# A change to a kernel

A Trainium2 kernel in raw Bass. Each change is traced through the code before it is run; then its result is given, and at the end why.

## The inputs

From the reference program:

~~~python
kernel_name = 'mk_hybrid_d1_jaxref_r4_53d7ef'
~~~

The reference program's inputs, by name, type and shape:

~~~text
L0_attn_a_X: float32 [2, 2048, 256]
L0_attn_a_ln1_w: float32 [2, 256]
L0_attn_a_ln1_b: float32 [2, 256]
L0_attn_a_ln2_w: float32 [2, 256]
L0_attn_a_ln2_b: float32 [2, 256]
L0_attn_a_WQ: float32 [2, 8, 256, 32]
L0_attn_a_WK: float32 [2, 8, 256, 32]
L0_attn_a_WV: float32 [2, 8, 256, 32]
L0_attn_a_gn_w: float32 [2, 256]
L0_attn_a_gn_b: float32 [2, 256]
L0_attn_a_WG: float32 [2, 256, 256]
L0_attn_a_WO: float32 [2, 256, 256]
L0_attn_a_ffn_w1: float32 [2, 256, 1024]
L0_attn_a_ffn_b1: float32 [2, 1024]
L0_attn_a_ffn_w2: float32 [2, 1024, 256]
L0_attn_a_ffn_b2: float32 [2, 256]
L0_attn_b_Wq: float32 [256, 256]
L0_attn_b_Wk: float32 [64, 256]
L0_attn_b_Wv: float32 [64, 256]
L0_attn_b_Wo: float32 [256, 256]
L0_attn_b_q_gain: float32 [16]
L0_attn_b_pair_mix: float32 [8, 2, 2]
L0_ffn_w_up: float32 [1024, 256]
L0_ffn_w_down: float32 [256, 1024]
~~~

## The kernel

This version passes the check below. Parts that the changes do not touch are left out, as marked.

~~~python
from contextlib import ExitStack
import numpy as np
import concourse.bass as bass
from concourse import mybir
F32 = mybir.dt.float32
F32R = mybir.dt.float32r
BF16 = mybir.dt.bfloat16
ALU = mybir.AluOpType
ACT = mybir.ActivationFunctionType
AX = mybir.AxisListType
P = 128
D = 256
# ... lines 13 to 15 left out
B, S = 2, 2048
L = 2
T = B * S
NT = T // P
TB = 4
NB = NT // TB
BT = TB * P
EPS = 1e-5
def at_least(eng, sem, value):
    if isinstance(value, int) and value <= 0:
        return
    eng.wait_ge(sem, value)
def apart(eng, waited):
    eng.sem_inc(waited, 1)
def skewed(eng, body, n, first=1, last=1):
# ... lines 31 to 39 left out
def live(idx, total):
    return not isinstance(idx, int) or 0 <= idx < total
def high_half(nc, job):
    src, hi, _ = job
    return nc.scalar.activation(hi, src, ACT.Copy)
def low_half(nc, job):
    src, hi, lo = job
# ... lines 47 to 49 left out
def last_block(b):
    return isinstance(b, int) and b == NB
# ... lines 52 to 55 left out
def at_start(idx):
    return isinstance(idx, int) and idx == 0
def ffn(nc, name, X, ident, lane, *, up, down, norm=None, hidden_bias=None, out_bias=None,
# ... lines 59 to 62 left out
    with ExitStack() as c:
        def sb(n, shape, dt=F32):
            return c.enter_context(nc.sbuf_tensor(f"{name}_{n}", shape, dt))
# ... lines 66 to 102 left out
        yp = [[bank(f"yp{k}{s}") for s in range(2)] for k in range(2)]
# ... lines 104 to 139 left out
        y_full = sem("y_full")
# ... lines 141 to 177 left out
        def fresh(b):
            return live(b, TOTAL) and not (ready and at_start(b)) and not done(b - 1)
# ... lines 180 to 227 left out
        def _(pool):
# ... lines 229 to 247 left out
            def window_gain():
# ... lines 249 to 252 left out
                nc.gpsimd.tensor_scalar(gain[:, 0:WH], gain[:, 0:WH], WD ** -0.5, None, ALU.mult).then_inc(gain_set, 1)
            def first_head_scales():
# ... lines 255 to 260 left out
                nc.gpsimd.tensor_tensor(rms[:, 2, :], rms[:, 1, :], window["gain"][:, :], ALU.mult).then_inc(head_scaled, 1)
# ... lines 262 to 275 left out
            def scales(b, k):
# ... lines 277 to 283 left out
                nc.gpsimd.tensor_scalar(work[:, 0, :], mv[:, k, :, 1], EPS, None, ALU.add).then_inc(work_done, 1)
# ... lines 285 to 287 left out
            def squared_scales(b, k):
# ... lines 289 to 292 left out
                nc.gpsimd.tensor_scalar(work[:, 0, :], var, EPS, None, ALU.add).then_inc(work_done, 1)
# ... lines 294 to 301 left out
                nc.gpsimd.tensor_scalar(work[:, 0, :], work[:, 2, :], 1e-8, None, ALU.mult).then_inc(work_done, 1)
# ... lines 303 to 306 left out
            def plain_scale(b, k):
# ... lines 308 to 310 left out
                nc.gpsimd.tensor_scalar(work[:, 0, :], mv[:, k, :, 1], EPS, None, ALU.add).then_inc(work_done, 1)
# ... lines 312 to 325 left out
            def add_squares(b, m):
# ... lines 327 to 329 left out
                nc.gpsimd.tensor_tensor(h_sq[:, m, :], h_sq[:, m, :], h_sq[:, m + 1, :], ALU.add).then_inc(sq_added, 1)
            def rows_rms(b):
# ... lines 332 to 336 left out
                nc.gpsimd.tensor_scalar(rms[:, 1, :], rms[:, 0, :], 1e-8, None, ALU.add).then_inc(rms_work, 1)
# ... lines 338 to 388 left out
        def _(dve):
# ... lines 390 to 431 left out
            def residual(b, k):
# ... lines 433 to 436 left out
                for s in range(2):
                    dve.wait_ge(y_full, 2 * b + s + 1)
# ... lines 439 to 443 left out
                    for t in (2 * s, 2 * s + 1):
                        one = rows(b, t).rearrange("p o d -> p (o d)")
                        nc.vector.scalar_tensor_tensor(out=one, in0=yp[k][s][:, (t % 2) * D:(t % 2 + 1) * D],
                                                       scalar=inv_rms[:, k, t:t + 1], in1=one,
                                                       op0=ALU.mult, op1=ALU.add).then_inc(y_done, 1)
            def centre_values():
                vw = values.rearrange("p k (h d) -> p k h d", h=H)
                dve.wait_ge(prefetched, 16 * len(loads))
                nc.vector.tensor_reduce(v_sums[:, :, :], vw, axis=AX.X, op=ALU.add).then_inc(v_summed, 1)
# ... lines 453 to 465 left out
            def ternary_piece(k):
                j, cols = k // 8, slice(BT * (k // 2 % 4), BT * (k // 2 % 4 + 1))
                src, out = make_ternary[j]
# ... lines 469 to 476 left out
            def mix_weights(step):
                wo, mix, out_hi, out_lo = window["wo"], window["mix"], window["out_hi"], window["out_lo"]
                for a in range(2):
# ... lines 480 to 484 left out
                    if step == 1:
                        dve.wait_ge(mix_first, a + 1)
                        nc.vector.scalar_tensor_tensor(out=mixed[:, 1, a, :], in0=wo[:, 1, :],
                                                       scalar=mix[:, 1, a:a + 1], in1=mixed[:, 0, a, :],
                                                       op0=ALU.mult, op1=ALU.add).then_inc(mix_whole, 1)
# ... lines 490 to 496 left out
            def first_square_sums():
                dve.wait_ge(v_cleared, 1)
                dve.wait_ge(sq_done, 1)
                nc.vector.tensor_reduce(window["sq_sum"][:, :], window["sq"][:, :, :],
                                        axis=AX.X, op=ALU.add).then_inc(sq_sum_done, 1)
# ... lines 502 to 505 left out
            def first_rotate():
                dve.wait_ge(raw_done, 1)
                heads, hd, rot = WH + WKV, WD // 2, window["rot"]
                src = window["raw"][:, 0, 0:heads * WD].rearrange("p (h d) -> p h d", h=heads)
# ... lines 510 to 517 left out
            def first_pad():
                heads, rot = WH + WKV, window["rot"]
                dve.wait_ge(rot_done, 1)
                nc.vector.tensor_tensor(rot[:, 0, :, :], rot[:, 0, :, :], rot[:, 1, :, :], ALU.add).then_inc(rot_sum_done, 1)
# ... lines 522 to 599 left out
        def _(act):
            def hidden(b, m):
                act.wait_ge(h_full, MF * b + m + 1)
                at_least(act, h_ready, MF * b + m - R + 1)
                if m == R - 1:
                    at_least(act, y_full, 2 * b)
                else:
                    at_least(act, h_used, (MF - 1) * (b if m >= R else b - 1) + (m - R) % MF + 1)
                if ternary and m in (1, 3, 7):
                    at_least(act, pool_sq, POOL_SQ * b + (m == 7))
                fn = ACT.Gelu if ternary else ACT.Silu
                bias = 0.0 if ternary else hidden_bias[:, m:m + 1]
                nc.scalar.activation(h[:, m % R, :], hp[m % 2][:, :], fn, bias=bias)
                nc.scalar.activation(h_hi[:, m % R, :], hp[m % 2][:, :], fn, bias=bias).then_inc(h_read, 1)
# ... lines 614 to 643 left out
            def for_next_stage(g, m):
# ... lines 645 to 655 left out
                if g == 2 and m >= 4 and make_ternary:
# ... lines 657 to 661 left out
                    src = make_ternary[j][0][:, 2 * BT * half:2 * BT * (half + 1)]
# ... lines 663 to 689 left out
        def _(pe):
            up_passes = [(xt_hi, w) for w in up] + [(xt_lo, up[0])]
            down_passes = [(h_hi, w) for w in down] + [(h_lo, down[0])]
            def up_product(b, m, k):
                if m == 0:
                    pe.wait_ge(xt_ready, KD * (b + 1))
                at_least(pe, h_read, MF * b + m - 1)
                todo = [(j, x, w) for j in range(KD) for x, w in up_passes]
                for n, (j, x, w) in enumerate(todo):
                    last = nc.tensor.matmul(hp[m % 2][:, :], w[:, j, m * P:(m + 1) * P], x[:, k, j, :],
                                            start=(n == 0), stop=(n == len(todo) - 1))
                last.then_inc(h_full, 1)
            def down_product(b, m, k, between=None):
# ... lines 703 to 705 left out
                for t in range(TB):
# ... lines 707 to 714 left out
                    if m == MF - 1 and t % 2 == 1:
                        last.then_inc(y_full, 1)
# ... lines 717 to 753 left out
            def transpose_sums(b):
                pe.wait_ge(sums_moved, b + 1)
                nc.tensor.transpose(sqp[:, 0:P], sq_sums[:, :], ident[:, :]).then_inc(ms_full, 1)
# ... lines 757 to 772 left out
            def made_before():
                if ready:
                    pe.sem_inc(tp_full, KD * BEGUN)
                if begun:
                    pe.sem_inc(h_full, MF)
                    pe.sem_inc(h_used, MF - 1)
                    pe.sem_inc(y_full, 2)
# ... lines 780 to 810 left out
H, HD = 8, 32
HG = 4
NG = H // HG
CPB = S // BT
def retention_tables():
# ... lines 816 to 823 left out
    cos = np.stack([dup(np.cos(angle) * up), dup(np.cos(angle) / up)], 1)
    sin = np.stack([dup(np.sin(angle) * up), dup(np.sin(angle) / up)], 1)
    sin[..., 0::2] *= -1.0
    rotary = np.stack([cos, sin], 1).reshape(S // P, P, 2, 2, HD).transpose(1, 0, 2, 3, 4)
    gamma = 1.0 - np.exp(np.linspace(np.log(1.0 / 32), np.log(1.0 / 128), H))
    p = np.arange(P, dtype=np.float64)[:, None]
    decay = np.repeat(gamma, HD)[None, :] ** -p
    group_eps = EPS * gamma[None, :] ** (-2.0 * p)
    row = np.arange(P)
    carry = np.stack([dup(vec)[row % HD] * gamma[HG * j + row // HD] ** P for j in range(NG)], 1)
    own = row[:, None] // HD == row[None, :] // HD
    state = carry[:, :, None] * own[:, None, :]
    causal = (row[None, :] >= row[:, None]).astype(np.float64)
    return {k: np.ascontiguousarray(v, np.float32) for k, v in
            dict(rotary=rotary, decay=decay, group_eps=group_eps, carry=carry, state_decay=state,
                 causal=causal).items()}
def retention(nc, name, X, ident, lane, *, qkv, gate, out_w, norm, gn, rotary, decay, group_eps, carry, state_decay,
              causal, next_up, next_down, next_bias, scratch, loads=(), halves=(), next_norm=None, first=None):
    with ExitStack() as c:
        def sb(n, shape, dt=F32):
            return c.enter_context(nc.sbuf_tensor(f"{name}_{n}", shape, dt))
        def sem(n):
            return nc.alloc_semaphore(f"{name}_{n}")
        HT = 2 * P
        if first is not None:
            v_sums = sb("v_weight_sums", [P, KD, H])
            table_set = sb("table_set", [P, 1])
        stats = sb("stats", [P, TB, 6])
        work = sb("scale_work", [P, 2, 2, TB])
# ... lines 853 to 859 stand in the diff
        pr = sb("probs", [P, 2, HG, NG, P])
        state = sb("state", [P, B, 2, NG, P])
        own_state = sb("own_state", [P, B, NG, HD])
        state_in = sb("state_in", [P, NG, HD])
# ... lines 864 to 867 left out
        sums = sb("sums", [P, 2, 2 * H])
        rstd = sb("rstd", [P, 2 * H])
# ... lines 870 to 874 left out
        sc = c.enter_context(nc.psum_tensor(f"{name}_sc", [P, HG, BT], F32))
        yp, kv, back, vp = (sc[:, h, HT:2 * HT] for h in range(HG))
# ... lines 877 to 906 left out
        qk_done = sem("qk_done")
# ... lines 908 to 914 left out
        pr_done = sem("pr_done")
        kv_full = sem("kv_full")
        in_done = sem("in_done")
        state_done = sem("state_done")
        y_full = sem("y_full")
        y_moved = sem("y_moved")
# ... lines 921 to 936 left out
        NH = NT // 2
        AHEAD = 2 * TB
# ... lines 939 to 942 left out
        def rows(i, at, t, n=1):
# ... lines 944 to 946 left out
        def fresh(b):
            return live(b, TOTAL) and not (first is None and at_start(b))
# ... lines 949 to 968 left out
        def _(pool):
            nc.gpsimd.memset(minus_half[:, :], -0.5).then_inc(consts_set, 1)
            nc.gpsimd.memset(state[:, :, :, :, :], 0.0).then_inc(consts_set, 1)
# ... lines 972 to 978 left out
            def scales(b, at):
                pool.wait_ge(mv_done, b + 1)
                at_least(pool, xn_done, b - 1)
                par = at % 2
# ... lines 983 to 985 left out
                nc.gpsimd.tensor_scalar(work[:, 0, kinds - 1, :], var, EPS, None, ALU.add).then_inc(eps_added, 1)
# ... lines 987 to 995 left out
                nc.gpsimd.tensor_tensor(work[:, 1, 0:kinds, :],
                                        mv[:, par, :, 0].unsqueeze(1).to_broadcast([P, kinds, TB]),
                                        scale[:, par, 0, 0:kinds, :], ALU.mult).then_inc(scale_work, 1)
                pool.wait_ge(scale_work, 2 * b + 2)
                apart(pool, pool_waited)
                nc.gpsimd.tensor_scalar(scale[:, par, 1, 0:kinds, :], work[:, 1, 0:kinds, :], -1.0, None, ALU.mult
                                        ).then_inc(scale_done, 1)
            def first_scale(b):
                pool.wait_ge(mv_done, b + 1)
                apart(pool, pool_waited)
                nc.gpsimd.tensor_scalar(work[:, 0, 0, :], mv[:, b, :, 1], 1.0 if first is None else 1.0 + EPS,
                                        EPS if first is None else EPS * EPS, ALU.mult, ALU.add).then_inc(eps_added, 1)
# ... lines 1008 to 1010 left out
            def scale_in_place(b):
                apart(pool, pool_waited)
                nc.gpsimd.tensor_scalar(work[:, 0, 1, :], mv[:, b, :, 1], EPS, None, ALU.add).then_inc(eps_added, 1)
# ... lines 1014 to 1017 left out
                nc.gpsimd.tensor_tensor(work[:, 1, 1, :], mv[:, b, :, 0], scale[:, b, 0, 1, :], ALU.mult
# ... lines 1019 to 1021 left out
                nc.gpsimd.tensor_scalar(scale[:, b, 1, 1, :], work[:, 1, 1, :], -1.0, None, ALU.mult
                                        ).then_inc(scale_done, 1)
            def second_scale():
                kinds = 2 if first is not None else 1
                pool.wait_ge(mv_done, NB + 2)
                pool.wait_ge(scale_work, 2 * NB + 1)
                apart(pool, pool_waited)
                nc.gpsimd.tensor_scalar(work[:, 0, 0, :], mv[:, 1, :, 1], EPS, None, ALU.add).then_inc(eps_added, 1)
                pool.wait_ge(eps_added, kinds * (NB + 1) + 1)
                nc.gpsimd.tensor_tensor(next_scale[:, 1, :], work[:, 0, 0, :], minus_half[:, 0:TB], ALU.pow
# ... lines 1032 to 1040 stand in the diff
                nc.gpsimd.tensor_tensor(rstd[:, :], sums[:, 1, :], minus_half[:, :], ALU.pow).then_inc(rstd_done, 1)
                pool.wait_ge(rstd_done, q + 1)
                groups = y[:, at % 2, :, :].rearrange("p t (h d) -> p (t h) d", h=H)
                nc.gpsimd.tensor_tensor(groups, groups, rstd[:, :].unsqueeze(2).to_broadcast([P, 2 * H, HD]),
                                        ALU.mult).then_inc(yn_done, 1)
            def gated(q, at):
                pool.wait_ge(yt_read, q + 1)
                half = at % 2
                nc.gpsimd.tensor_tensor(yt[:, :, :], yt[:, :, :], gt[:, at // 2 % 2, :, HT * half:HT * (half + 1)],
                                        ALU.mult).then_inc(gy_done, 1)
            def body(i):
                for k in range(U):
                    n = U * i + k - AHEAD
                    if live(n, NT):
                        rotary_sum(n, k)
                    if k % TB == TB - 1 and fresh(2 * i + k // TB):
# ... lines 1057 to 1067 left out
                    at = (k - AHEAD - 4) // 2
                    if k % 2 == 0 and live(4 * i + at, NH):
                        group_rstd(4 * i + at, at)
                    at = (k - AHEAD - 5) // 2
# ... lines 1072 to 1075 left out
        def _(dve):
            def centre_values():
                vw = first["values"].rearrange("p k (h d) -> p k h d", h=H)
                dve.wait_ge(qkv_loaded, 16)
                nc.vector.tensor_reduce(v_sums[:, :, :], vw, axis=AX.X, op=ALU.add).then_inc(v_summed, 1)
                dve.wait_ge(v_summed, 1)
                for j in range(KD):
                    last = nc.vector.scalar_tensor_tensor(
                        out=vw[:, j, :, :], in0=v_sums[:, j, :].unsqueeze(2).to_broadcast([P, H, HD]),
                        scalar=-1.0 / HD, in1=vw[:, j, :, :], op0=ALU.mult, op1=ALU.add)
# ... lines 1086 to 1098 left out
            def statistics(b, i, at, t):
                if t == 0:
                    at_least(dve, mv_done, b)
                if first is not None and not last_block(b) and not after_last(b) and (t == 0 or at_start(b)):
# ... lines 1103 to 1112 left out
            def input_low(b, j, at):
                dve.wait_ge(xt_read, KD * b + j + 1)
                par = at % 2
                nc.vector.tensor_tensor(xt_lo[:, par, j, :], xt[:, j, :], xt_hi[:, par, j, :].bitcast(F32),
# ... lines 1117 to 1128 stand in the diff
                                                   ALU.mult)
                last.then_inc(qk_read, 1)
            def masked(n, at):
# ... lines 1132 to 1138 stand in the diff
                                        ALU.mult).then_inc(pr_done, 1)
            def values(n, at):
                dve.wait_ge(v_full, n + 1)
                at_least(dve, y_full, n - 1)
                nc.vector.tensor_tensor(v[:, at % 2, :, :].rearrange("p h d -> p (h d)"), vp, decay[:, :], ALU.mult
                                        ).then_inc(v_done, 1)
            def next_state(n, at):
                t, par = at % TB, at // TB % 2
                dve.wait_ge(kv_full, n + 1)
                at_least(dve, state_done, n if t else n - TB)
                nc.vector.tensor_tensor(state_in[:, :, :], kv[:, 0:NG * HD].rearrange("p (j e) -> p j e", j=NG),
                                        own_state[:, par, :, :], ALU.add).then_inc(in_done, 1)
                dve.wait_ge(in_done, n + 1)
                nc.vector.tensor_tensor(own_state[:, par, :, :], state_in[:, :, :],
                                        carry[:, :].unsqueeze(2).to_broadcast([P, NG, HD]), ALU.mult)
                nc.vector.tensor_tensor(state[:, par, (t + 1) % 2, :, :].rearrange("p j (h e) -> p j h e", h=HG),
                                        state_in[:, :, :].unsqueeze(2).to_broadcast([P, NG, HG, HD]),
                                        state_decay[:, :, :].rearrange("p j (h e) -> p j h e", h=HG), ALU.mult
                                        ).then_inc(state_done, 1)
            def square_sums(q):
                dve.wait_ge(sq_done, q + 1)
                at_least(dve, rstd_done, q)
                nc.vector.tensor_reduce(sums[:, 0, :], y_sq[:, :, :].rearrange("p t (h d) -> p (t h) d", h=H),
                                        axis=AX.X, op=ALU.add).then_inc(sq_sum_done, 1)
                dve.wait_ge(sq_sum_done, q + 1)
                nc.vector.tensor_tensor(sums[:, 1, :].rearrange("p (t h) -> p t h", t=2),
                                        sums[:, 0, :].rearrange("p (t h) -> p t h", t=2),
                                        group_eps[:, :].unsqueeze(1).to_broadcast([P, 2, H]), ALU.add
# ... lines 1167 to 1171 left out
            def residual(q, i, at):
# ... lines 1173 to 1176 left out
                nc.vector.tensor_tensor(x_rows, pj[1][:, :].rearrange("p (t d) -> p t d", t=2), x_rows, ALU.add
                                        ).then_inc(wo_done, 1)
            def first_normalise(b):
# ... lines 1180 to 1182 left out
                for t in range(TB):
                    last = nc.vector.tensor_scalar(xn[:, t, :], X[:, CPB * TB * b + t, :], mv[:, b, t, 0:1],
                                                   scale[:, b, 0, 0, t:t + 1],
                                                   ALU.subtract, ALU.mult)
                last.then_inc(xn_done, 1)
            def next_normalise():
                dve.wait_ge(next_scaled, 1)
                dve.wait_ge(tp_full, KD * (NB + 1))
                for t in range(TB):
                    last = nc.vector.tensor_scalar(xn[:, t, :], X[:, TB + t, :], mv[:, 1, t, 0:1],
                                                   next_scale[:, 1, t:t + 1], ALU.subtract, ALU.mult)
# ... lines 1194 to 1201 left out
                                        ).then_inc(h_ready, 1)
            def next_residual():
                for s in range(2):
                    dve.wait_ge(next_y_full, s + 1)
# ... lines 1206 to 1211 stand in the diff
                hidden_low(0)
                next_normalise()
                residual(NH - 3, i, NH - 3 - 4 * i)
                hidden_low(1)
# ... lines 1216 to 1229 left out
            def body(i):
# ... lines 1231 to 1233 left out
                for k in range(U):
                    n = U * i + k - AHEAD
                    if first is not None and at_start(n):
                        dve.wait_ge(rotary_loaded, 16 * 2)
                    if live(n, NT):
                        rotate(n, i, k - AHEAD)
# ... lines 1240 to 1255 left out
                    if k % 2 == 0:
                        at = (k - AHEAD - 4) // 2
                        if live(4 * i + at, NH):
                            square_sums(4 * i + at)
                        at = (k - AHEAD - 6) // 2
                        if live(4 * i + at, NH):
                            gated_low(4 * i + at)
                    else:
                        at = (k - AHEAD) // TB + 1
                        if fresh(2 * i + at) and not at_start(n - 1):
                            input_low(2 * i + at, k % TB // 2, at)
                        if first is not None and at_start(i) and k == U - 1:
                            own_low(2)
                            own_low(3)
# ... lines 1270 to 1277 stand in the diff
                        if k % TB < TB - 1:
                            statistics(2 * i + k // TB, i, k // TB, k % TB)
                        if k % TB == TB - 2:
                            statistics(2 * i + k // TB, i, k // TB, TB - 1)
# ... lines 1282 to 1299 left out
        def _(act):
# ... lines 1301 to 1308 left out
            def rows_in_place(b, i, at):
                for t in range(TB):
                    row = rows(i, at, t).rearrange("p o d -> p (o d)")
                    last = nc.scalar.activation(row, row, ACT.Identity, bias=scale[:, at % 2, 1, 1, t:t + 1],
                                                scale=scale[:, at % 2, 0, 1, t:t + 1])
                last.then_inc(x_done, 1)
            def own_high(j):
                high_half(nc, first["halves"][j]).then_inc(own_hi_done, 1)
            def inputs(b, j, at):
# ... lines 1318 to 1320 left out
                par = at % 2
# ... lines 1322 to 1335 left out
            def columns_out(n, at):
                act.wait_ge(y_full, n + 1)
                at_least(act, back_full, n - 1)
                nc.scalar.activation(y_cols[:, at % 2, :, :].rearrange("p j n -> p (j n)"), yp, ACT.Copy
                                     ).then_inc(y_moved, 1)
            def rows_out(n, q, at):
                act.wait_ge(back_full, n + 1)
                if at % 2 == 0:
                    at_least(act, yt_full, q - 1)
                nc.scalar.activation(y[:, at // 2 % 2, at % 2, :], back, ACT.Copy).then_inc(y_done, 1)
            def squares(q, at):
                act.wait_ge(y_done, 2 * q + 2)
                at_least(act, sq_sum_done, q)
                nc.scalar.activation(y_sq[:, :, :], y[:, at % 2, :, :], ACT.Square, scale=HD ** -0.5
# ... lines 1350 to 1361 left out
            def hidden(m):
                act.wait_ge(h_full, m + 1)
                at_least(act, h_ready, m - R + 1)
                at_least(act, h_used, m - R + 1)
                bias = next_bias[:, m:m + 1]
                nc.scalar.activation(h[:, m % R, :], hp[m % 2][:, :], ACT.Silu, bias=bias)
                nc.scalar.activation(h_hi[:, m % R, :], hp[m % 2][:, :], ACT.Silu, bias=bias).then_inc(h_read, 1)
            def next_inputs(j):
                act.wait_ge(next_tp_full, j + 1)
                act.wait_ge(xt_ready, KD * NB + j + 1)
                act.wait_ge(v_full, NT)
                for out in (xt[:, j, :], xt_hi[:, 1, j, :]):
                    last = nc.scalar.activation(out, next_tp[j], ACT.Identity,
# ... lines 1375 to 1388 stand in the diff
                hidden(2)
                gated_high(NH - 2)
                hidden(3)
                normed(NH - 1)
                hidden(4)
                gated_high(NH - 1)
                hidden(5)
                next_inputs(0)
                next_inputs(1)
                hidden(6)
                hidden(7)
            def body(i):
                if isinstance(i, int) and i == N + 1:
                    drain()
                    return
# ... lines 1404 to 1411 stand in the diff
                    if live(n - 3, NT):
                        rows_out(n - 3, q, k - AHEAD - 3)
                    if t % 2 == 0:
                        half = (k - AHEAD - 4) // 2
                        if live(4 * i + half, NH):
                            squares(4 * i + half, half)
# ... lines 1418 to 1427 stand in the diff
                        if live(n, NT):
                            gates(b, t // 2, at)
                    else:
                        if first is not None and at_start(i) and k == TB + 1:
# ... lines 1432 to 1437 stand in the diff
                            act.wait_ge(gate_loaded, 16)
                            own_high(3)
                        half = (k - AHEAD - 5) // 2
                        if live(4 * i + half, NH):
# ... lines 1442 to 1448 left out
                    if at_start(i) and k == U - 1 and first is not None:
                        act.wait_ge(scale_done, 1)
                        rows_in_place(0, i, 0)
# ... lines 1452 to 1469 left out
        def _(pe):
# ... lines 1471 to 1490 left out
            def project_values(n, at):
# ... lines 1492 to 1494 left out
                at_least(pe, pr_done, n - 1)
# ... lines 1496 to 1505 left out
            def transposes(b, j, m):
# ... lines 1507 to 1512 left out
                for t in range(TB):
                    last = nc.tensor.transpose(transposed(b, j)[:, t * P:(t + 1) * P], xn[:, t, j * P:(j + 1) * P],
                                               ident[:, :])
                last.then_inc(tp_full, 1)
            def transpose_heads(n, at):
                pe.wait_ge(qk_done, n + 1)
                at_least(pe, tq_done, n)
                for f in range(2):
                    for j in range(NG):
# ... lines 1522 to 1534 stand in the diff
                        strip = slice(HD * h, HD * (h + 1))
                        last = nc.tensor.matmul(sc[:, h, j * P:(j + 1) * P], qkt[strip, at % 2, 1, j, :],
                                                qkt[strip, at % 2, 0, j, :], start=True, stop=True)
                last.then_inc(sc_full, 1)
            def chunk_out(n, at):
                t, par = at % TB, at // TB % 2
# ... lines 1541 to 1556 stand in the diff
                        last = nc.tensor.matmul(yp[strip, j * P:(j + 1) * P], v[:, at % 2, HG * j + h, :],
                                                pr[:, at % 2, h, j, :], start=False, stop=(j == NG - 1))
                last.then_inc(y_full, 1)
            def transpose_back(n, at):
                pe.wait_ge(y_moved, n + 1)
                at_least(pe, y_done, n)
                if live(n + 1, NT):
                    pe.wait_ge(pr_done, n + 2)
                for j in range(NG):
                    last = nc.tensor.transpose(back[:, j * P:(j + 1) * P], y_cols[:, at % 2, j, :], ident[:, :])
                last.then_inc(back_full, 1)
            def transpose_outputs(q, at):
# ... lines 1569 to 1573 left out
                for j in range(KD):
                    for t in range(2):
                        col = j * HT + t * P
                        last = nc.tensor.transpose(tr[1][:, col:col + P], y[:, at % 2, t, j * P:(j + 1) * P],
                                                   ident[:, :])
# ... lines 1579 to 1594 left out
            def up_product(m):
                if m == 0:
                    pe.wait_ge(xt_ready, KD * (NB + 1))
                    pe.wait_ge(qk_read, NT)
                elif m == 1:
                    pe.wait_ge(tq_done, NT)
                else:
                    pe.wait_ge(h_read, m - 1)
                three(hp[m % 2][:, :], lambda a, j: next_up[a][:, j, m * P:(m + 1) * P], lambda a, j: xs[a][:, 0, j, :]
                      ).then_inc(h_full, 1)
# ... lines 1605 to 1617 left out
            def next_transposes(j):
                pe.wait_ge(next_xn_done, 1)
                if j == 1:
                    pe.wait_ge(y_done, NT)
                for t in range(TB):
                    last = nc.tensor.transpose(next_tp[j][:, t * P:(t + 1) * P], xn[:, t, j * P:(j + 1) * P], ident[:, :])
# ... lines 1624 to 1633 stand in the diff
                up_product(2)
                down_product(0)
                up_product(3)
                out_product(NH - 2)
                down_product(1)
                transpose_outputs(NH - 1, NH - 1)
                up_product(4)
                down_product(2)
                up_product(5)
# ... lines 1643 to 1646 left out
                up_product(6)
                down_product(4)
                up_product(7)
# ... lines 1650 to 1652 left out
            def body(i):
# ... lines 1654 to 1656 left out
                for k in range(U):
                    n, t = U * i + k - AHEAD, k % TB
                    b, at = 2 * i + (k - AHEAD) // TB, (k - AHEAD) // TB
                    if live(n, NT):
                        project_heads(n, b, k - AHEAD)
                    if at_start(n) and first is None:
# ... lines 1663 to 1668 stand in the diff
                        if live(n, NT):
                            gate_product(b, t // 2, 4 * i + (k - AHEAD) // 2, at)
                        if fresh(b + 1) and not at_start(n):
                            transposes(b + 1, t // 2, 4 * i + (k - AHEAD) // 2 + 2)
                    else:
                        half = (k - AHEAD - 7) // 2
                        if live(4 * i + half, NH):
                            out_product(4 * i + half)
                        half = (k - AHEAD - 5) // 2
                        if live(4 * i + half, NH):
# ... lines 1679 to 1686 stand in the diff
                        transpose_back(n - 2, k - 2)
            skewed(pe, body, N, first=2, last=2)
WH, WKV, WD = 16, 4, 16
WIN = 64
# ... lines 1691 to 1694 left out
def window_tables():
# ... lines 1696 to 1698 left out
    cos, sin = np.cos(angle), np.sin(angle)
    tab = np.stack([np.concatenate([cos, cos], 1), np.concatenate([sin, -sin], 1)], 1)
# ... lines 1701 to 1703 left out
    own, before = np.where(m <= n, 0.0, MASKED), np.where(m > n, 0.0, MASKED)
# ... lines 1705 to 1710 left out
def window_attention(nc, name, X, ident, lane, *, qkv, out_w, gain, win_rotary, masks, ident_b, ident_r, minus_half,
                     padded, kt, v_odd, v_even, raw, sq, sq_sum, rms, rot):
    R = 4
    with ExitStack() as c:
        def sb(n, shape, dt=F32):
            return c.enter_context(nc.sbuf_tensor(f"{name}_{n}", shape, dt))
        def sem(n):
            return nc.alloc_semaphore(f"{name}_{n}")
        NH = WH + WKV
# ... lines 1720 to 1739 left out
        sc = c.enter_context(nc.psum_tensor(f"{name}_sc", [P, WKV, BT], F32))
# ... lines 1741 to 1778 left out
        y_full = sem("y_full")
        y_moved = sem("y_moved")
# ... lines 1781 to 1793 left out
        def fresh(n):
            return live(n, NT) and not (isinstance(n, int) and n < TB)
# ... lines 1796 to 1817 left out
        def _(pool):
# ... lines 1819 to 1828 left out
            def next_scales():
# ... lines 1830 to 1832 left out
                nc.gpsimd.tensor_scalar(next_work[:, 0, :], var, EPS, None, ALU.add).then_inc(next_work_done, 1)
# ... lines 1834 to 1847 left out
            def norm_scale(n, k):
# ... lines 1849 to 1851 left out
                nc.gpsimd.tensor_scalar(work[:, :], mv[:, k % 2, 1:2], EPS, None, ALU.add).then_inc(eps_added, 1)
# ... lines 1853 to 1869 left out
            def head_scales(n):
# ... lines 1871 to 1875 left out
                nc.gpsimd.tensor_tensor(rms[:, 2, :], rms[:, 1, :], gain[:, :], ALU.mult).then_inc(rms_done, 1)
# ... lines 1877 to 1902 left out
        def _(dve):
# ... lines 1904 to 1940 left out
            def normalise(n, i, k, lag):
                dve.wait_ge(scale_done, n + 1)
                at_least(dve, tp_full, n - 1)
                par = (k - lag) % 2
# ... lines 1945 to 1951 left out
            def rotate(n, i, k, lag):
# ... lines 1953 to 1955 left out
                src = raw[:, at % 2, 0:NH * WD].rearrange("p (h d) -> p h d", h=NH)
# ... lines 1957 to 1966 left out
            def square_sums(n):
# ... lines 1968 to 1970 left out
                nc.vector.tensor_reduce(head_sums(n)[:, :], sq[:, :, :],
                                        axis=AX.X, op=ALU.add).then_inc(sq_sum_done, 1)
# ... lines 1973 to 1980 left out
            def pad(n, k):
# ... lines 1982 to 1984 left out
                nc.vector.tensor_tensor(
                    padded[:, k % 2, :, :, 0:WD].rearrange("p c g d -> p (c g) d"), rot[:, 0, :, :],
                    rms[:, 2, :].unsqueeze(2).to_broadcast([P, NH, WD]), ALU.mult).then_inc(padded_done, 1)
# ... lines 1988 to 1996 left out
            def divide(n, k):
# ... lines 1998 to 2002 left out
                nc.vector.tensor_tensor(yn[:, :, :].rearrange("p c (e d) -> p (c e) d", d=WD), rows[:, :, 0:WD],
                                        inv[:, k % 2, :].unsqueeze(2).to_broadcast([P, NC * PAIRS * WKV, WD]),
                                        ALU.mult).then_inc(yn_done, 1)
# ... lines 2006 to 2015 left out
            def residual(n, i, k, lag):
                dve.wait_ge(wo_full, C0 + n + 1)
                x_row = X[:, row(i, k, lag), :].rearrange("p o d -> p (o d)")
                nc.vector.tensor_tensor(x_row, pj[:, 0:D], x_row, ALU.add).then_inc(wo_done, 1)
# ... lines 2020 to 2078 left out
        def _(act):
# ... lines 2080 to 2115 left out
            def columns_out(n):
                act.wait_ge(y_full, n + 1)
                at_least(act, back_full, n)
                nc.scalar.activation(y_cols[:, :, :].rearrange("p c n -> p (c n)"), wide[:, :], ACT.Copy
                                     ).then_inc(y_moved, 1)
# ... lines 2121 to 2177 left out
        def _(pe):
# ... lines 2179 to 2215 left out
            def transpose_keys(n, k):
# ... lines 2217 to 2219 left out
                nc.tensor.transpose(tr[:, D:D + P], padded[:, k % 2, 2 * PAIRS, :, :].rearrange("p g d -> p (g d)"),
                                    ident[:, :]).then_inc(tk_full, 1)
# ... lines 2222 to 2266 left out
            def weighted(n, k):
# ... lines 2268 to 2280 left out
                last.then_inc(y_full, 1)
            def transpose_back(n):
                pe.wait_ge(y_moved, n + 1)
                for s in range(NC * PAIRS):
                    last = nc.tensor.transpose(wide[:, s * P:(s + 1) * P], y_cols[:, s, :], ident[:, :])
                last.then_inc(back_full, 1)
# ... lines 2287 to 2363 left out
def hybrid_block(nc, d, out):
    x_blocks = d["x"].rearrange("(b q) d -> b q d", q=BT)
    out_blocks = out.rearrange("(b q) d -> b q d", q=BT)
    with ExitStack() as ctx:
        def sb(n, shape, dt=F32, at=ctx):
            return at.enter_context(nc.sbuf_tensor(n, shape, dt))
# ... lines 2370 to 2375 left out
        kept = {n: sb(f"c_{n}", list(d[n].shape)) for n in ("ident", "ln1", "ln2", "gn", "b1", "b2")}
        ident = kept["ident"]
# ... lines 2378 to 2396 left out
        win_stage, at = {}, 0
        for n in ("win_wqkv", "win_wo", "pair_mix", "q_gain", "win_rotary", "win_masks"):
            src = d[n].rearrange("(k p) n -> p k n", p=P) if n == "win_wqkv" else d[n]
# ... lines 2400 to 2453 left out
        NH = WH + WKV
# ... lines 2455 to 2471 left out
def lay_out(i):
# ... lines 2473 to 2484 left out
    return dict(
# ... lines 2486 to 2498 left out
        ident=np.eye(P, dtype=np.float32),
# ... lines 2500 to 2512 left out
~~~

## The check

Each version is built for the chip and then run in the instruction-level simulator with its race detector on. The run must end, and the outputs must be finite and agree with the reference within bounds. A version can fail by a data race, a semaphore race, a deadlock, NaN or inf, wrong values, a read of memory that it has not written, or a refusal by the build. The simulator fills memory that was never written with NaN and refuses most reads of bytes that still belong to an earlier tile. The race detector takes semaphore waits and drains, with what follows from them, as order. Queue order serves between TensorE's matmuls and transposes, except in the row-tile case below; on another engine it does not order a compute instruction's write after an earlier compute instruction's read, whatever the distance. It also counts as data races, when nothing orders them, two engines on one PSUM bank and 32-partition quadrant, reads included; two matmuls from different row tiles of one tiling mode into one bank and quadrant; and two Pool instructions in which different Q7 cores both read or both write the same 16 partitions, the cores being counted from each operand's start partition. A wait on an engine's compute instruction covers its earlier compute instructions. Most reads of SBUF or PSUM bytes last written under another tensor's name are refused, padding included.

## Change 1, to the kernel above

~~~diff
--- before.py
+++ after.py
@@ -853,7 +853,7 @@
         scale = sb("scale", [P, 2, 2, 2, TB])
         minus_half = sb("minus_half", [P, 2 * H])
         xn, xt, xt_hi, xt_lo, mv, next_scale = lane
-        qk = sb("qk", [P, 2, 2, H, HD])
+        qk = sb("qk", [P, TB, 2, H, HD])
         qk_sin = sb("qk_sin", [P, 2, 2, H, HD])
         v = sb("v", [P, 2, H, HD])
         qkt = sb("qkt", [P, 2, 2, NG, P])
@@ -1032,9 +1032,8 @@
                                         ).then_inc(next_scaled, 1)
             def rotary_sum(n, at):
                 pool.wait_ge(qk_read, n + 1)
-                r = at % 2
-                nc.gpsimd.tensor_tensor(qk[:, r, :, :, :], qk[:, r, :, :, :], qk_sin[:, r, :, :, :], ALU.add
-                                        ).then_inc(qk_done, 1)
+                r, whole_ = at % 2, qk[:, at % TB, :, :, :]
+                nc.gpsimd.tensor_tensor(whole_, whole_, qk_sin[:, r, :, :, :], ALU.add).then_inc(qk_done, 1)
             def group_rstd(q, at):
                 pool.wait_ge(var_done, q + 1)
                 at_least(pool, yn_done, q)
@@ -1117,12 +1116,13 @@
                                         ALU.subtract).then_inc(xt_ready, 1)
             def rotate(n, i, at):
                 dve.wait_ge(qk_full, n + 1)
-                at_least(dve, kv_full, n - 1)
+                at_least(dve, kv_full, n - 3)
+                at_least(dve, qk_done, n - 1)
                 r, t, pair = at % 2, at % TB, i + at // TB // 2
                 src = pj[0][:, :].rearrange("p (a h d) -> p a h d", a=2, h=H)
                 tab = rotary[:, bass.ds(TB * pair + t, 1), :, :, :].rearrange("p o f a d -> p (o f) a d")
                 cos = tab[:, 0, :, :].unsqueeze(2).to_broadcast([P, 2, H, HD])
-                nc.vector.tensor_tensor(qk[:, r, :, :, :], src, cos, ALU.mult)
+                nc.vector.tensor_tensor(qk[:, t, :, :, :], src, cos, ALU.mult)
                 for o in range(2):
                     sin = tab[:, 1, :, o::2].unsqueeze(2).to_broadcast([P, 2, H, HD // 2])
                     last = nc.vector.tensor_tensor(qk_sin[:, r, :, :, o::2], src[:, :, :, 1 - o::2], sin,
@@ -1132,7 +1132,9 @@
                 dve.wait_ge(sc_full, n + 1)
                 if live(n + 1, NT):
                     dve.wait_ge(v_full, n + 2)
-                at_least(dve, y_full, n - 1)
+                else:
+                    dve.wait_ge(y_full, n)
+                at_least(dve, y_moved, n)
                 nc.vector.tensor_tensor(pr[:, at % 2, :, :, :],
                                         sc[:, :, 0:HT].rearrange("p h (j n) -> p h j n", j=NG),
                                         causal[:, :].unsqueeze(1).unsqueeze(1).to_broadcast([P, HG, NG, P]),
@@ -1206,6 +1208,7 @@
                     two = X[:, 2 * s:2 * s + 2, :]
                     nc.vector.tensor_tensor(two, next_y[s].rearrange("p (t d) -> p t d", t=2), two, ALU.add)
             def drain(i):
+                next_state(NT - 2, NT - 2)
                 masked(NT - 1, NT - 1)
                 square_sums(NH - 2)
                 gated_low(NH - 3)
@@ -1270,8 +1273,8 @@
                         at = (k - AHEAD - 7) // 2
                         if live(4 * i + at, NH):
                             residual(4 * i + at, i, at)
-                    if live(n - 1, NT):
-                        next_state(n - 1, k - 1)
+                    if live(n - 2, NT):
+                        next_state(n - 2, k - 2)
                     if at_start(i) and k >= TB:
                         pass
                     elif fresh(2 * i + k // TB) or (after_last(2 * i + k // TB) and i == N):
@@ -1375,14 +1378,14 @@
                                                 bias=next_norm[:, 1, j:j + 1], scale=next_norm[:, 0, j:j + 1])
                 last.then_inc(next_xt_read, 1)
             def drain():
-                columns_out(NT - 2, NT - 2)
                 rows_out(NT - 3, NH - 2, NT - 3)
                 squares(NH - 2, NH - 2)
+                columns_out(NT - 2, NT - 2)
                 gated_high(NH - 3)
                 hidden(0)
+                hidden(1)
+                rows_out(NT - 2, NH - 1, NT - 2)
                 columns_out(NT - 1, NT - 1)
-                rows_out(NT - 2, NH - 1, NT - 2)
-                hidden(1)
                 rows_out(NT - 1, NH - 1, NT - 1)
                 squares(NH - 1, NH - 1)
                 normed(NH - 2)
@@ -1404,8 +1407,6 @@
                 for k in range(U):
                     n, t = U * i + k - AHEAD, k % TB
                     b, at = 2 * i + (k - AHEAD) // TB, (k - AHEAD) // TB
-                    if live(n - 2, NT):
-                        columns_out(n - 2, k - 2)
                     if at_start(n - 2):
                         inputs(1, 0, 1)
                     q = 4 * i + (k - AHEAD - 3) // 2
@@ -1418,10 +1419,13 @@
                         half = (k - AHEAD - 6) // 2
                         if live(4 * i + half, NH):
                             gated_high(4 * i + half)
-                        if t == 0 and fresh(b + 1) and not at_start(b) and not at_start(b + 1):
+                        ahead = t == 0 and fresh(b + 1) and not at_start(b) and not at_start(b + 1)
+                        if ahead:
                             normalise(b + 1, i, at + 1)
-                            if first is not None and not last_block(b + 1):
-                                rows_in_place(b + 1, i, at + 1)
+                        if live(n - 2, NT):
+                            columns_out(n - 2, k - 2)
+                        if ahead and first is not None and not last_block(b + 1):
+                            rows_in_place(b + 1, i, at + 1)
                         if t == 2 and first is not None and at_start(b):
                             act.wait_ge(scale_done, 2)
                             rows_in_place(1, i, at + 1)
@@ -1432,6 +1436,8 @@
                             act.wait_ge(early_loaded, 16 * len(first["early"]))
                         if fresh(b + 1) and not at_start(n - 1):
                             inputs(b + 1, t // 2, at + 1)
+                        if live(n - 2, NT):
+                            columns_out(n - 2, k - 2)
                         if first is not None and at_start(i) and k == U - 1:
                             act.wait_ge(v_centred, 1)
                             own_high(2)
@@ -1522,13 +1528,14 @@
                         col = (f * NG + j) * P
                         last = nc.tensor.transpose(
                             tr[0][:, col:col + P],
-                            qk[:, at % 2, f, HG * j:HG * (j + 1), :].rearrange("p h d -> p (h d)"), ident[:, :])
+                            qk[:, at % TB, f, HG * j:HG * (j + 1), :].rearrange("p h d -> p (h d)"), ident[:, :])
                 last.then_inc(tq_full, 1)
             def scores(n, at):
                 pe.wait_ge(tq_done, n + 1)
                 pe.wait_ge(v_done, n + 1)
-                at_least(pe, y_moved, n)
-                at_least(pe, in_done, n)
+                at_least(pe, pr_done, n)
+                at_least(pe, y_moved, n - 1)
+                at_least(pe, in_done, n - 1)
                 at_least(pe, y_done, n - 1)
                 for j in range(NG):
                     for h in range(HG):
@@ -1541,16 +1548,20 @@
                 if at_start(n):
                     pe.wait_ge(consts_set, 3)
                 pe.wait_ge(pr_done, n + 1)
+                at_least(pe, y_moved, n)
+                at_least(pe, in_done, n)
                 for j in range(NG):
                     for h in range(HG):
                         strip = slice(HD * h, HD * (h + 1))
-                        last = nc.tensor.matmul(kv[strip, j * HD:(j + 1) * HD], qk[:, at % 2, 1, HG * j + h, :],
+                        last = nc.tensor.matmul(kv[strip, j * HD:(j + 1) * HD], qk[:, at % TB, 1, HG * j + h, :],
                                                 v[:, at % 2, HG * j + h, :], start=True, stop=True)
                 last.then_inc(kv_full, 1)
                 at_least(pe, state_done, n if t else n - TB)
                 for j in range(NG):
-                    nc.tensor.matmul(yp[:, j * P:(j + 1) * P], state[:, par, t % 2, j, :],
-                                     qkt[:, at % 2, 0, j, :], start=(j == 0), stop=False)
+                    for h in range(HG):
+                        strip = slice(HD * h, HD * (h + 1))
+                        nc.tensor.matmul(yp[strip, j * P:(j + 1) * P], state[:, par, t % 2, j, strip],
+                                         qkt[:, at % 2, 0, j, :], start=(j == 0), stop=False)
                 for j in range(NG):
                     for h in range(HG):
                         strip = slice(HD * h, HD * (h + 1))
@@ -1624,10 +1635,11 @@
                 last.then_inc(next_tp_full, 1)
             def drain():
                 scores(NT - 1, NT - 1)
+                chunk_out(NT - 2, NT - 2)
                 up_product(0)
+                up_product(1)
+                transpose_back(NT - 2, NT - 2)
                 chunk_out(NT - 1, NT - 1)
-                transpose_back(NT - 2, NT - 2)
-                up_product(1)
                 out_product(NH - 3)
                 transpose_back(NT - 1, NT - 1)
                 transpose_outputs(NH - 2, NH - 2)
@@ -1663,6 +1675,8 @@
                         pe.sem_inc(tp_full, KD)
                     if live(n - 1, NT):
                         scores(n - 1, k - 1)
+                    if live(n - 2, NT):
+                        chunk_out(n - 2, k - AHEAD - 2)
                     if live(n, NT):
                         project_values(n, k - AHEAD)
                     if t % 2 == 0:
@@ -1679,8 +1693,6 @@
                             transpose_outputs(4 * i + half, half)
                     if live(n, NT):
                         transpose_heads(n, k)
-                    if live(n - 1, NT):
-                        chunk_out(n - 1, k - AHEAD - 1)
                     if at_start(n - 1):
                         transposes(1, 0, 2)
                     if live(n - 2, NT):
~~~

### Trace

1. The hunks, in order.
 - `qk` goes from 2 to `TB`=4 slots; that is 4096 B more per partition.
 - `rotary_sum` indexes `qk` by `at % TB`; `qk_sin` stays at `at % 2`.
 - `rotate` waits `kv_full` n-3 and `qk_done` n-1, and writes `qk[:, t]`.
 - `masked` replaces `y_full` n-1 by `y_full` n in the last case only, and adds `y_moved` n.
 - The DVE drain gains `next_state(NT-2)`; the body moves to `next_state(n-2)`.
 - The ACT drain and body move `columns_out` after `rows_out`/`squares`, `normalise` or `inputs`.
 - `transpose_heads` and the kv products index `qk` by `at % TB`.
 - `scores` waits `pr_done` n, `y_moved` n-1, `in_done` n-1. `chunk_out` gains `y_moved` n, `in_done` n.
 - The state product is split into four strips on bank 0.
 - The PE body runs `chunk_out(n-2)` right after `scores(n-1)`; the PE drain is reordered.

2. Banks. `sc` is [P, HG, 512] F32, so head h has bank h. Scores take columns 0:256 of each bank. `yp`, `kv`, `back`, `vp` take the upper halves of banks 0, 1, 2, 3.

3. `qk` slots. `rotate(5)` writes slot 1, last held by chunk 1. Its readers are `rotary_sum(1)`, `transpose_heads(1)` and the kv products of `chunk_out(1)`. The wait `kv_full` ≥ 2 is the count after `chunk_out(1)`, and the Trainium skill's PSUM page says matmuls complete in program order. `qk_sin` slot 1 was read by `rotary_sum(3)`; `qk_done` ≥ 4 covers it. Index forms: `rotate` uses t=at%4 with at=k-8, Pool and PE use k%4, `chunk_out` uses (k-10)%4; for chunk n-2 all equal (n-2)%4. Closed.

4. `chunk_out(n-2, k-AHEAD-2)` at k=0: at=-10, t=2, par=-3%2=1, which is the last part of the preceding odd block. At k=2: at=-8, t=0, par=0. `next_state(n-2, k-2)` at k=0: at=-2, t=2, par=1. They agree.

5. `pr`. Does `masked(n)` overwrite what `chunk_out(n-2)` reads? It waits `v_full` n+2, set by `project_values(n+1)`, which PE issues after `chunk_out(n-1)`. The last one, `masked(31)`, waits `y_full` 31, set by `chunk_out(30)`. Closed. `v`: `values(n)` waits `y_full` n-1, which is chunk n-2. `qkt`: the copy of chunk n must follow `tq_full` n+1, set after `chunk_out(n-2)`; the copy's lines are left out.

6. Bank collisions, step n. PE runs `scores(n-1)` (all banks), `chunk_out(n-2)` (0, 1), `project_values(n)` (3), `transpose_back(n-2)` (2).
 - Before `scores(n-1)`: `pr_done` n-1 ends `masked(n-2)`; `y_moved` n-2 ends `columns_out(n-3)`; `in_done` n-2 ends the kv read of n-3; `y_done` n-2 ends `rows_out(n-3)`; `v_done` n ends the `vp` read.
 - `masked(n-1)` reads every bank: `v_full` n+1 puts it after `chunk_out(n-2)` and `project_values(n)`, and `y_moved` n-1 after ACT's read of bank 0.
 - `transpose_back(n-2)` waits `pr_done` n, so after `masked(n-1)`.
 - `next_state(n-2)` reads bank 1; `scores(n)` waits `in_done` n-1.
 No pair is left open.

7. PE against PE. Scores use 32-row tiles with 128 columns; the next instructions, kv and state products, use 128 rows with 32 columns. These are different tiling modes, so the check's row-tile clause does not apply, and queue order serves. Within scores, row tile h writes bank h only.

8. The strip split. `state[:, par, t % 2, j, strip]` is [128, 32], out is `yp[strip, j*P:...]`, [32, 128], starting at 0/32/64/96. It computes the same rows as the 128-column product. For each quadrant, `start` at j=0 clears the bank's bits there, j=1 finds them clear and overwrites, and the `pr` products then add. The first-half score columns are not accumulated afterwards. Values hold.

9. State order. `chunk_out(n)` waits `state_done` n (t>0) or n-4. `next_state(n)` writes slot (t+1)%2 after `kv_full` n+1, which covers chunk n-1's read.

10. `state_in` at t=0. `next_state(4)` waits only `state_done` 0, yet `next_state(3)` reads `state_in` just before. The earlier cover could come from `pr_done` via `masked(4)`, but now `next_state(3)` is in step 5, where the printed DVE calls do not show it ahead of `masked(4)`. `in_done` 4 covers only its first instruction. Is the write after the reads unordered? `next_state(4)` is in step 6, k even, where `square_sums(1)` is issued first. It runs `dve.wait_ge(sq_sum_done, q + 1)` on its own reduce, issued after all of `next_state(3)`. A wait on an engine's compute instruction covers its earlier compute instructions. For n=28, step 30 has `square_sums(13)`, live. Every t=0 chunk after chunk 0 lands on such an even step. Closed.

11. Deadlock in the body. `scores(n-1)` needs `y_done` n-2: `rows_out(n-3)`, early in ACT step n, needing `transpose_back(n-3)` of PE step n-1. `chunk_out(n-2)` needs `columns_out(n-3)` and `next_state(n-3)`, both of step n-1. `columns_out(n-2)` then releases `masked(n-1)`, which releases `transpose_back(n-2)`. The `inputs` placed before `columns_out` in odd steps uses transposes issued in the even step before. `tq_done` n must come from step n-1 or earlier; the copy is in left-out lines, but neither printed drain part shows one although `scores(31)` opens the PE drain. No cycle appears.

12. Drain. PE: `scores(31)`, then `chunk_out(30)` with `pr_done` 31, `y_moved` 30, `in_done` 30 from the body. Then `up_product(0)` and `(1)`, behind `qk_read` 32 and `tq_done` 32. ACT: `rows_out(29)`, `squares(14)`, `columns_out(30)` gives `y_moved` 31. DVE: `next_state(30)` gives `in_done` 31, `masked(31)` gives `pr_done` 32. `transpose_back(30)` goes, then `chunk_out(31)` (needs 32, 31, 31). ACT `hidden(0)`, `hidden(1)` need products issued earlier; then `rows_out(30)`, `columns_out(31)`, `transpose_back(31)`. All are met. `y_cols` reuse is held by `back_full` n-1.

13. ACT's `rows_in_place` still follows `normalise`, whose lines are left out, and the inserted `columns_out` removes no wait. The SBUF total cannot be formed from the printed lines, so 4 KiB more stays a small risk.

14. No fault is found. The riskiest new access is `next_state` rewriting `state_in` at t=0, closed by `dve.wait_ge(sq_sum_done, q + 1)`; next is bank 0 shared by `masked` and `columns_out`, closed by `at_least(dve, y_moved, n)`. The forecast is a pass, with space and the left-out copy of the heads as the remaining doubt.

Verdict before the run: it passes the check (chance of passing: 80 in 100).

### Result

The version passed the check.

## Why change 1 passed

A near version failed with a data race:

~~~text
PsumBankConflict: PSUM bank conflict (core 0): DVE READ(ret0_sc) and the earlier Activation READ(ret0_sc) both use PSUM bank 4, partitions 0-31, and nothing orders them: the earlier instruction is Activation instruction #22 and engine DVE is only synchronized with Activation instructions through #19.
Prior Instruction I-1424 : ACT Activation wait:S[ret0_y_full]>=1 out=[dt.float32@ret0_y_cols_set:[[512, 128], [1, 256]]] in=[dt.float32@ret0_sc_set+256:[[2048, 128], [1, 256]], 0, 1, 0] func=ActivationFunctionType.Copy  update:S[ret0_y_moved]++1
[cut]
~~~

From that version to this one:

~~~diff
--- before.py
+++ after.py
@@ -1135,5 +1135,5 @@
                 else:
                     dve.wait_ge(y_full, n)
-                at_least(dve, y_full, n - 1)
+                at_least(dve, y_moved, n)
                 nc.vector.tensor_tensor(pr[:, at % 2, :, :, :],
                                         sc[:, :, 0:HT].rearrange("p h (j n) -> p h j n", j=NG),
@@ -1417,13 +1417,14 @@
                         if live(4 * i + half, NH):
                             squares(4 * i + half, half)
-                        if live(n - 2, NT):
-                            columns_out(n - 2, k - 2)
                         half = (k - AHEAD - 6) // 2
                         if live(4 * i + half, NH):
                             gated_high(4 * i + half)
-                        if t == 0 and fresh(b + 1) and not at_start(b) and not at_start(b + 1):
+                        ahead = t == 0 and fresh(b + 1) and not at_start(b) and not at_start(b + 1)
+                        if ahead:
                             normalise(b + 1, i, at + 1)
-                            if first is not None and not last_block(b + 1):
-                                rows_in_place(b + 1, i, at + 1)
+                        if live(n - 2, NT):
+                            columns_out(n - 2, k - 2)
+                        if ahead and first is not None and not last_block(b + 1):
+                            rows_in_place(b + 1, i, at + 1)
                         if t == 2 and first is not None and at_start(b):
                             act.wait_ge(scale_done, 2)
~~~

The place most easily broken is bank 0, where `masked(n)` on DVE reads `sc[:, :, 0:HT]` and `columns_out(n-1)` on ACT reads `yp`, the upper half of the same bank. Before the change, `scores` waited `at_least(pe, y_moved, n)`, so `sc_full` n+1 already implied that `columns_out(n-1)` was done. The change loosens that wait to n-1 and moves chunk n-1's output product behind `scores(n)`. Only `at_least(dve, y_moved, n)` in `masked` now keeps the two reads apart.

The near version had `at_least(dve, y_full, n - 1)` there. Its message names a DVE read and an earlier Activation read of `ret0_sc`, bank 4, partitions 0-31. The Activation instruction waits `y_full`>=1 and raises `y_moved`, so it is `columns_out(0)`; the DVE reader is likely `masked(1)`, whose new wait is `y_moved` 1.

The rule that two engines' reads of one bank and quadrant collide is in the check's text, the message and the Trainium skill's PSUM page, which measured it for ScalarE and VectorE reads. The new wait adds no cycle: `columns_out(n-1)` needs `chunk_out(n-1)`, which needs `pr_done` n, that is `masked(n-1)`, not `masked(n)`.

On a chip. No chip run of this version is shown, and a pass in the simulator leaves that open.

The trace in hindsight. The forecast was right. Step 6 decided it: `masked(n-1)` is placed "after ACT's read of bank 0" by `y_moved` n-1, the wait whose absence the near version's run shows as a race.

One statement is false. Step 10 says `next_state(4)` "waits only `state_done` 0". The "only" is false: `next_state(4)` also waits `kv_full` 5, though the printed lines do not show that wait to cover the later reads of `state_in`: it leads back to `in_done` 4, and to `masked(4)`, whose place against `next_state(3)` is not printed. The step's `square_sums` closing stands.

Steps 5, 11 and 13 rested on left-out lines. The pass settles those doubts and the SBUF space.

To carry over. When a producer's wait is loosened so that TensorE can run ahead, list what other engines inherited through it. Here a DVE read and an ACT read of different columns in one PSUM bank needed an order of their own again, and a direct wait gives it.
